# A change to a kernel

A Trainium2 kernel in raw Bass. Each change is traced through the code before it is run; then its result is given, and at the end why.

## The inputs

The reference program's inputs, by name, type and shape:

~~~text
x: float32 [6250, 256]
src: int32 [106250]
dst: int32 [106250]
edge_attr_2: float32 [106250, 2]
edge_attr_256: float32 [106250, 256]
L0_gnn_Wq: float32 [256, 256]
L0_gnn_bq: float32 [256]
L0_gnn_Wk: float32 [256, 256]
L0_gnn_bk: float32 [256]
L0_gnn_Wv: float32 [256, 256]
L0_gnn_bv: float32 [256]
L0_gnn_We: float32 [256, 256]
L0_gnn_Ws: float32 [256, 256]
L0_gnn_bs: float32 [256]
L1_gnn_W_forward: float32 [64, 256]
L1_gnn_W_reverse: float32 [64, 256]
L1_gnn_attn_forward: float32 [1, 4, 64]
~~~

## The kernel

This version passes the check below.

~~~python
from contextlib import ExitStack
import concourse.bass as bass
from concourse import mybir
P = 128
N, E, D = 6250, 106250, 256
NT = (N + P - 1) // P
NPAD = NT * P
LAST_NODES = N - (NT - 1) * P
G = 8
ROWS = G * P
STEP = ROWS - 1
NG = (E - 1 + STEP - 1) // STEP
LAST_ROWS = E - (NG - 1) * STEP
PAD_DST = 8191.0
FAR = -1e38
TABW = 264
MSGW = TABW + 1
ALL_ROUNDS = ROWS // P
assert NG <= P and LAST_ROWS < ROWS and NG % 2 == 0
RANK, DIDX, END, DIR0, DIR1 = range(5)
NF = 5
ALU = mybir.AluOpType
ACT = mybir.ActivationFunctionType
AX = mybir.AxisListType
F32 = mybir.dt.float32
I32 = mybir.dt.int32
def at_least(eng, sem, value):
    if isinstance(value, int) and value <= 0:
        return
    eng.wait_ge(sem, value)
def hold(eng, sem, value, passed):
    at_least(eng, sem, value)
    if not isinstance(value, int):
        eng.sem_inc(passed, 1)
def sweep(eng, body, first, last, stop):
    for i in range(first):
        body(i, i % 2)
    with eng.Fori(first // 2, last // 2) as turn_:
        body(turn_ * 2, 0)
        body(turn_ * 2 + 1, 1)
    for i in range(last, stop):
        body(i, i % 2)
def uses(g, parity, per_use):
    return (g - parity) * (per_use // 2) + per_use
class Scope:
    def __init__(self, nc, ctx):
        self.nc, self.ctx = nc, ctx
    def sb(self, name, shape, dt=F32):
        return self.ctx.enter_context(self.nc.sbuf_tensor(name, shape, dt))
    def ps(self, name, shape):
        return self.ctx.enter_context(self.nc.psum_tensor(name, shape, F32))
    def sem(self, name):
        return self.ctx.enter_context(self.nc.semaphore(name))
def prepare_edges(nc, keep, src, dst, edge_attr_2, pen_d, tab0, tab1):
    with ExitStack() as ctx:
        m = Scope(nc, ctx)
        srci, dsti = m.sb("srci", [P, ROWS], I32), m.sb("dsti", [P, ROWS], I32)
        srcf, dstf, dstc = m.sb("srcf", [P, ROWS]), m.sb("dstf", [P, ROWS]), m.sb("dstc", [P, ROWS])
        dirs = m.sb("dirs", [P, ROWS, 2])
        cut = m.sb("cut", [P, ROWS + 1])
        pen = m.sb("pen", [P, ROWS + 1])
        rank, didx = m.sb("rank", [P, ROWS]), m.sb("didx", [P, ROWS])
        empty = m.sb("empty", [P, 2, TABW])
        topf, topi = m.sb("topf", [1, 2]), keep["top"]
        pt = [m.ps(f"pt{b}", [P, 512]) for b in range(2)]
        s_clear, s_load, s_cols, s_pen = m.sem("s_clear"), m.sem("s_load"), m.sem("s_cols"), m.sem("s_pen")
        s_cut, s_id, s_tr, s_ev = m.sem("s_cut"), m.sem("s_id"), m.sem("s_tr"), m.sem("s_ev")
        s_top, s_empty, s_tab = m.sem("s_top"), m.sem("s_empty"), m.sem("s_tab")
        ident, metaf, metai = keep["ident"], keep["metaf"], keep["metai"]
        floats = {RANK: rank[:, :], DIDX: didx[:, :], END: cut[:, 1:ROWS + 1],
                  DIR0: dirs[:, :, 0], DIR1: dirs[:, :, 1]}
        jobs = []
        for half in range(2):
            for k, a in floats.items():
                out = metaf[:, :, k * G + 4 * half:k * G + 4 * half + 4].rearrange("p g t -> p t g")
                jobs.append((a, half, out))
            for k, a in ((0, srcf[:, :]), (1, dstc[:, :])):
                out = metai[:, :, 4 * half:4 * half + 4, k].rearrange("p g t -> p t g")
                jobs.append((a, half, out))
        block = ctx.enter_context(nc.Block())
        @block.sync
        def _(sp):
            sp.wait_ge(s_clear, 3)
            for flat, tile, w in ((src, srci[:, :], 1), (dst, dsti[:, :], 1),
                                  (edge_attr_2.rearrange("e c -> (e c)"), dirs[:, :, :].rearrange("p r c -> p (r c)"), 2)):
                rows = bass.AP(tensor=flat.tensor, offset=0, ap=[[STEP * w, NG - 1], [1, ROWS * w]])
                sp.dma_start(tile[0:NG - 1, :], rows).then_inc(s_load, 16)
                tail = flat[(NG - 1) * STEP * w:E * w].rearrange("(a b) -> a b", a=1)
                sp.dma_start(tile[NG - 1:NG, 0:LAST_ROWS * w], tail).then_inc(s_load, 16)
            sp.wait_ge(s_empty, 2)
            for k, tab in enumerate((tab0, tab1)):
                sp.dma_start(tab.rearrange("(p t) d -> p t d", p=P),
                             empty[:, k, :].unsqueeze(1).to_broadcast([P, NT, TABW])).then_inc(s_tab, 16)
            sp.wait_ge(s_cols, 1)
            sp.dma_start(pen_d, pen[0:NG, :]).then_inc(s_pen, 16)
            sp.wait_ge(s_pen, 16)
            sp.wait_ge(s_tab, 32)
        @block.gpsimd
        def _(pool):
            pool.memset(ident[:, :], 0.0).then_inc(s_id, 1)
            pool.wait_ge(s_id, 1)
            pool.affine_select(out=ident[:, :], in_=ident[:, :], compare_op=ALU.not_equal, fill=1.0,
                               base=0, pattern=[[-1, P]], channel_multiplier=1).then_inc(s_id, 1)
            pool.iota(keep["iotai"][:, :], pattern=[[1, ROWS]], base=0, channel_multiplier=0).then_inc(s_id, 1)
        @block.vector
        def _(v):
            v.memset(srci[:, :], 0).then_inc(s_clear, 1)
            v.memset(dsti[:, :], int(PAD_DST)).then_inc(s_clear, 1)
            v.memset(dirs[:, :, :], 0.0).then_inc(s_clear, 1)
            v.memset(empty[:, :, :], 0.0).then_inc(s_empty, 1)
            v.wait_ge(s_empty, 1)
            v.memset(empty[:, 1, 260:TABW], FAR).then_inc(s_empty, 1)
            v.memset(cut[:, 0:1], 0.0)
            v.memset(cut[:, ROWS:ROWS + 1], 0.0)
            v.wait_ge(s_id, 3)
            v.tensor_copy(keep["iota"][:, :], keep["iotai"][:, :])
            v.wait_ge(s_load, 96)
            v.tensor_copy(srcf[:, :], srci[:, :])
            v.tensor_copy(dstf[:, :], dsti[:, :]).then_inc(s_cut, 1)
            v.wait_ge(s_cut, 1)
            v.tensor_tensor(cut[:, 1:ROWS], dstf[:, 0:ROWS - 1], dstf[:, 1:ROWS], ALU.not_equal)
            v.tensor_scalar(dstc[:, :], dstf[:, :], float(N - 1), None, ALU.min).then_inc(s_cut, 1)
            v.wait_ge(s_cut, 2)
            v.tensor_scalar(pen[:, :], cut[:, :], FAR, None, ALU.mult)
            v.tensor_tensor_scan(rank[:, ::-1], cut[:, ROWS:0:-1], cut[:, ROWS:0:-1], 0.0, ALU.add, ALU.max)
            v.scalar_tensor_tensor(out=didx[:, :], in0=dstf[:, :], scalar=-PAD_DST, in1=cut[:, 1:ROWS + 1],
                                   op0=ALU.add, op1=ALU.mult).then_inc(s_cols, 1)
            for n, (_, _, out) in enumerate(jobs):
                v.wait_ge(s_tr, n + 1)
                v.tensor_copy(out, pt[n % 2][:, 0:4 * NG].rearrange("p (t g) -> p t g", t=4)).then_inc(s_ev, 1)
            v.wait_ge(s_tr, len(jobs) + 1)
            v.tensor_reduce(topf[:, 0:1], pt[0][0:1, 0:NG], AX.X, ALU.max).then_inc(s_top, 1)
            v.wait_ge(s_top, 1)
            v.tensor_copy(topi[:, :], topf[:, 0:1]).then_inc(s_top, 1)
        @block.tensor
        def _(pe):
            pe.wait_ge(s_id, 2)
            pe.wait_ge(s_cols, 1)
            for n, (a, half, _) in enumerate(jobs):
                at_least(pe, s_ev, n - 1)
                for t in range(4):
                    lo = (4 * half + t) * P
                    last = pe.transpose(pt[n % 2][:, t * NG:(t + 1) * NG], a[0:NG, lo:lo + P], ident[0:NG, 0:NG])
                last.then_inc(s_tr, 1)
            pe.wait_ge(s_ev, len(jobs))
            pe.transpose(pt[0][0:1, 0:NG], rank[0:NG, 0:1], ident[0:NG, 0:NG]).then_inc(s_tr, 1)
def norm_steps(v, i, b, x, st, mv, nrm, q):
    v.bn_stats(st[b][:, :], x).then_inc(q["stats"], 1)
    hold(v, q["stats"], i + 1, q["passed"])
    v.bn_aggr(mv[b][:, :], st[b][:, :]).then_inc(q["mv"], 1)
    v.wait_ge(q["root"], i + 1)
    v.reciprocal(nrm[b][:, 0:1], nrm[b][:, 2:3]).then_inc(q["recip"], 1)
    v.wait_ge(q["recip"], i + 1)
    v.scalar_tensor_tensor(out=nrm[b][:, 1:2], in0=mv[b][:, 0:1], scalar=-1.0, in1=nrm[b][:, 0:1],
                           op0=ALU.mult, op1=ALU.mult).then_inc(q["nrm"], 1)
def norm_relu(a, i, b, x, h, mv, nrm, eps, q):
    a.wait_ge(q["mv"], i + 1)
    a.activation(nrm[b][:, 2:3], mv[b][:, 1:2], ACT.Sqrt, bias=eps[:, 0:1]).then_inc(q["root"], 1)
    a.wait_ge(q["nrm"], i + 1)
    at_least(a, q["turned"], i - 1)
    a.activation(h[b][:, :], x, ACT.Relu, bias=nrm[b][:, 1:2], scale=nrm[b][:, 0:1]).then_inc(q["h"], 1)
def turn(pe, i, b, h, hps, ident, q):
    pe.wait_ge(q["h"], i + 1)
    at_least(pe, q["hT"], i - 1)
    for k in range(2):
        last = pe.transpose(hps[b][:, k * P:(k + 1) * P], h[b][:, k * P:(k + 1) * P], ident[:, :])
    last.then_inc(q["turned"], 1)
def project_nodes(nc, keep, x, Wq, bq, Wk, bk, Wv, bv, Ws, bs, q_d, kv_d, skip_d):
    with ExitStack() as ctx:
        m = Scope(nc, ctx)
        W = m.sb("Wqkvs", [P, 2, 4 * D])
        bias = m.sb("bias4", [P, 4 * D])
        xt = [m.sb(f"xt{b}", [P, D]) for b in range(2)]
        h = [m.sb(f"h{b}", [P, D]) for b in range(2)]
        hT = [m.sb(f"hT{b}", [P, D]) for b in range(2)]
        res = [m.sb(f"res{b}", [P, 4 * D]) for b in range(2)]
        st = [m.sb(f"st{b}", [P, 6]) for b in range(2)]
        mv = [m.sb(f"mv{b}", [P, 2]) for b in range(2)]
        nrm = [m.sb(f"nrm{b}", [P, 3]) for b in range(2)]
        eps = m.sb("eps", [P, 1])
        hps = [m.ps(f"hps{b}", [P, 512]) for b in range(2)]
        proj = [m.ps(f"proj{b}", [P, 4 * D]) for b in range(2)]
        q = {n: m.sem(f"n0_{n}") for n in ("passed", "stats", "mv", "root", "recip", "nrm", "h", "turned", "hT", "proj", "sum",
                                           "res", "w", "scaled", "eps")}
        s_x = [m.sem(f"n0_x{b}") for b in range(2)]
        s_out = [m.sem(f"n0_out{b}") for b in range(2)]
        ident = keep["ident"]
        block = ctx.enter_context(nc.Block())
        @block.sync
        def _(sp):
            for n, (w, b_) in enumerate(((Wq, bq), (Wk, bk), (Wv, bv), (Ws, bs))):
                sp.dma_start(W[:, :, n * D:(n + 1) * D], w.rearrange("(k p) n -> p k n", p=P)).then_inc(q["w"], 16)
                sp.dma_start(bias[:, n * D:(n + 1) * D],
                             b_.rearrange("(a n) -> a n", a=1).to_broadcast([P, D])).then_inc(q["w"], 16)
            def load(i, b):
                at_least(sp, q["res"], i - 1)
                if isinstance(i, int) and i == NT - 1:
                    sp.dma_start(xt[b][0:LAST_NODES, :], x[i * P:N, :]).then_inc(s_x[b], 16)
                else:
                    sp.dma_start(xt[b][:, :], x[bass.ds(i * P, P), :]).then_inc(s_x[b], 16)
            def store(i, b):
                sp.wait_ge(q["res"], i + 1)
                rows = bass.ds(i * P, P)
                sp.dma_start(q_d[rows, :], res[b][:, 0:D]).then_inc(s_out[b], 16)
                sp.dma_start(kv_d[rows, :], res[b][:, D:3 * D]).then_inc(s_out[b], 16)
                sp.dma_start(skip_d[rows, :], res[b][:, 3 * D:]).then_inc(s_out[b], 16)
            load(0, 0)
            load(1, 1)
            def both(i, b):
                store(i, b)
                if not isinstance(i, int) or i + 2 < NT:
                    load(i + 2, b)
            sweep(sp, both, 2, NT - 3, NT)
            for b in range(2):
                sp.wait_ge(s_out[b], 48 * ((NT + 1 - b) // 2))
        @block.vector
        def _(v):
            v.memset(eps[:, :], 1e-5).then_inc(q["eps"], 1)
            v.wait_ge(q["w"], 128)
            v.tensor_scalar(W[:, :, 0:D], W[:, :, 0:D], 32.0 ** -0.5, None, ALU.mult)
            v.tensor_scalar(bias[:, 0:D], bias[:, 0:D], 32.0 ** -0.5, None, ALU.mult).then_inc(q["scaled"], 1)
            v.wait_ge(q["scaled"], 1)
            def norm(i, b):
                v.wait_ge(s_x[b], uses(i, b, 16))
                norm_steps(v, i, b, xt[b][:, :], st, mv, nrm, q)
            def finish(i, b):
                v.wait_ge(q["proj"], i + 1)
                if not (isinstance(i, int) and i < 2):
                    v.wait_ge(s_out[b], uses(i, b, 48) - 48)
                for k in range(2):
                    last = v.tensor_tensor(res[b][:, k * 512:(k + 1) * 512], proj[b][:, k * 512:(k + 1) * 512],
                                           bias[:, k * 512:(k + 1) * 512], ALU.add)
                last.then_inc(q["sum"], 1)
                v.wait_ge(q["sum"], i + 1)
                v.tensor_tensor(res[b][:, 3 * D:], res[b][:, 3 * D:], xt[b][:, :], ALU.add).then_inc(q["res"], 1)
            def step(i, b):
                if not (isinstance(i, int) and i >= NT):
                    norm(i, b)
                if not (isinstance(i, int) and i < 1):
                    finish(i - 1, 1 - b)
            sweep(v, step, 4, NT - 1, NT + 1)
        @block.scalar
        def _(a):
            a.wait_ge(q["eps"], 1)
            def step(i, b):
                a.wait_ge(s_x[b], uses(i, b, 16))
                norm_relu(a, i, b, xt[b][:, :], h, mv, nrm, eps, q)
                a.wait_ge(q["turned"], i + 1)
                at_least(a, q["proj"], i - 1)
                a.activation(hT[b][:, :], hps[b][:, 0:D], ACT.Copy).then_inc(q["hT"], 1)
            sweep(a, step, 2, NT - 1, NT)
        @block.tensor
        def _(pe):
            pe.wait_ge(q["scaled"], 1)
            def step(i, b):
                turn(pe, i, b, h, hps, ident, q)
                pe.wait_ge(q["hT"], i + 1)
                at_least(pe, q["sum"], i - 1)
                for n in range(2):
                    for k in range(2):
                        last = pe.matmul(proj[b][:, n * 512:(n + 1) * 512], hT[b][:, k * P:(k + 1) * P],
                                         W[:, k, n * 512:(n + 1) * 512], start=(k == 0), stop=(k == 1))
                last.then_inc(q["proj"], 1)
            sweep(pe, step, 2, NT - 1, NT)
def edge_layer(nc, keep, layer, pen_d, tab, kv_d=None, q_d=None, edge_attr=None, We_d=None, fr_d=None):
    first = layer == 0
    H = 8 if first else 4
    C = D // 8 if first else 64
    PARTS = 4 if first else 2
    TP = G // PARTS
    FRW = 2 * (C + H)
    DEN = D
    with ExitStack() as ctx:
        m = Scope(nc, ctx)
        L = f"L{layer}_"
        two = range(2)
        if first:
            KV = [m.sb(f"{L}KV{b}", [P, G, 2 * D]) for b in two]
            Q = [m.sb(f"{L}Q{b}", [P, G, D]) for b in two]
            ea = [m.sb(f"{L}ea{b}", [P, G, D]) for b in two]
            eaT = [m.sb(f"{L}eaT{b}", [P, 4 * P]) for b in two]
            We = m.sb(f"{L}We", [P, 2, D])
            VAL = [m.sb(f"{L}VE{b}", [P, G, D]) for b in two]
            T = [m.ps(f"{L}T{b}", [P, 512]) for b in two]
            Ep = [m.ps(f"{L}E{b}", [P, 512]) for b in two]
        else:
            FR = [m.sb(f"{L}FR{b}", [P, G, FRW]) for b in two]
            VAL = [m.sb(f"{L}M{b}", [P, G, C + H]) for b in two]
        idx = [m.sb(f"{L}idx{b}", [P, G, 2], I32) for b in two]
        alpha = [m.sb(f"{L}alpha{b}", [P, G, H]) for b in two]
        pen = [m.sb(f"{L}pen{b}", [H, ROWS + 1]) for b in two]
        fwd = m.sb(f"{L}fwd", [H, ROWS])
        top = [m.sb(f"{L}top{b}", [H, ROWS]) for b in two]
        dif = [m.sb(f"{L}dif{b}", [H, ROWS + 1]) for b in two]
        far = m.sb(f"{L}far", [H, 1])
        wgt = [m.sb(f"{L}wgt{b}", [P, (G + 1) * H]) for b in two]
        msg = [m.sb(f"{L}msg{b}", [P, G, MSGW]) for b in two]
        mask = [m.sb(f"{L}mask{b}", [P, G, P]) for b in two]
        O = [m.sb(f"{L}O{b}", [P, TABW]) for b in two]
        node = [m.sb(f"{L}node{b}", [P, 1], I32) for b in two]
        opened = [m.sb(f"{L}open{b}", [1, DEN + H]) for b in two]
        carry = [m.sb(f"{L}carry{b}", [1, DEN + H]) for b in two]
        turned = m.ps(f"{L}aT", [P, ROWS])
        back = m.ps(f"{L}back", [P, 512])
        Op = m.ps(f"{L}Op", [P, 512])
        names = ["passed", "kj", "ve", "prod", "alpha", "fwd", "top", "dif", "aT", "back", "wgt", "row0", "den", "mx", "msg",
                 "mask", "carry", "sum", "rows", "idx", "t", "tT", "e", "scaled", "setup", "we"]
        s = {n: m.sem(L + n) for n in names}
        s_in = [[m.sem(f"{L}in{b}_{p}") for p in range(PARTS)] for b in two]
        s_ea = [m.sem(f"{L}ea_in{b}") for b in two]
        s_pen = [m.sem(f"{L}pen_in{b}") for b in two]
        s_put = [m.sem(f"{L}put{b}") for b in two]
        per_part = 16 * TP * (2 if first else 1)
        ident, metaf, metai, iota = keep["ident"], keep["metaf"], keep["metai"], keep["iota"]
        need_rounds = keep["top"]
        block = ctx.enter_context(nc.Block())
        def choose(eng, program):
            most = eng.value_load(need_rounds[0:1, 0:1])
            with eng.If(most < P):
                program(1)
            with eng.Else():
                program(ALL_ROUNDS)
        def live(i):
            return not isinstance(i, int) or 0 <= i < NG
        @block.sync
        def _(sp):
            if first:
                sp.dma_start(We[:, :, :], We_d.rearrange("(k p) n -> p k n", p=P)).then_inc(s["we"], 16)
            def step(i, b):
                if first:
                    at_least(sp, s["t"], 4 * (i - 1))
                    if isinstance(i, int) and i == NG - 1:
                        full = LAST_ROWS // P
                        lo = i * STEP
                        sp.dma_start(ea[b][:, 0:full, :], edge_attr[lo:lo + full * P, :].rearrange("(t p) d -> p t d", p=P)
                                     ).then_inc(s_ea[b], 16)
                        sp.dma_start(ea[b][0:LAST_ROWS % P, full, :], edge_attr[lo + full * P:E, :]).then_inc(s_ea[b], 16)
                    else:
                        sp.dma_start(ea[b][:, :, :], edge_attr[bass.ds(i * STEP, ROWS), :].rearrange(
                            "(t p) d -> p t d", p=P)).then_inc(s_ea[b], 16)
                at_least(sp, s["top"], i - 1)
                sp.dma_start(pen[b][:, :], pen_d[bass.ds(i, 1), :].to_broadcast([H, ROWS + 1])).then_inc(s_pen[b], 16)
            sweep(sp, step, 4, NG - 2, NG)
        @block.gpsimd
        def _(pool):
            def program(rounds):
                lag = 4 if rounds == 1 else 2
                def gather(i, b, p):
                    t0 = p * TP
                    hold(pool, s["alpha"], PARTS * (i - 2) + p + 1, s["passed"])
                    pool.tensor_copy(idx[b][:, t0:t0 + TP, :], metai[:, i, t0:t0 + TP, :]).then_inc(s["idx"], 1)
                    hold(pool, s["idx"], PARTS * i + p + 1, s["passed"])
                    for t in range(t0, t0 + TP):
                        if first:
                            pool.indirect_dma_start(out=KV[b][:, t, :], out_offset=None, in_=kv_d,
                                                    in_offset=bass.IndirectOffsetOnAxis(ap=idx[b][:, t, 0:1], axis=0)
                                                    ).then_inc(s_in[b][p], 16)
                            pool.indirect_dma_start(out=Q[b][:, t, :], out_offset=None, in_=q_d,
                                                    in_offset=bass.IndirectOffsetOnAxis(ap=idx[b][:, t, 1:2], axis=0)
                                                    ).then_inc(s_in[b][p], 16)
                        else:
                            pool.indirect_dma_start(out=FR[b][:, t, :], out_offset=None, in_=fr_d,
                                                    in_offset=bass.IndirectOffsetOnAxis(ap=idx[b][:, t, 0:1], axis=0)
                                                    ).then_inc(s_in[b][p], 16)
                def put(g, b):
                    for r in range(rounds):
                        c = b if rounds == 1 else r % 2
                        hold(pool, s["rows"], rounds * g + r + 1, s["passed"])
                        pool.indirect_dma_start(out=tab, out_offset=bass.IndirectOffsetOnAxis(ap=node[c][:, 0:1], axis=0),
                                                in_=O[c][:, :], in_offset=None, bounds_check=N - 1, oob_is_err=False
                                                ).then_inc(s_put[c], 16)
                def step(i, b):
                    for p in range(PARTS):
                        if live(i):
                            gather(i, b, p)
                        if p == PARTS // 2 - 1 and live(i - lag):
                            put(i - lag, b)
                sweep(pool, step, 4, NG - 2, NG + lag)
                for c in range(2):
                    pool.wait_ge(s_put[c], 16 * rounds * NG // 2)
            choose(pool, program)
        @block.tensor
        def _(pe):
            if first:
                pe.wait_ge(s["we"], 16)
            def program(rounds):
                def attr_turn(i, b, p):
                    n = 4 * i + p
                    if p == 0:
                        pe.wait_ge(s_ea[b], uses(i, b, 16) + (16 if isinstance(i, int) and i == NG - 1 else 0))
                    at_least(pe, s["tT"], n - 1)
                    for u in range(2):
                        for k in range(2):
                            last = pe.transpose(T[p % 2][:, (2 * u + k) * P:(2 * u + k + 1) * P],
                                                ea[b][:, 2 * p + u, k * P:(k + 1) * P], ident[:, :])
                    last.then_inc(s["t"], 1)
                def attr_project(i, b, p):
                    n = 4 * i + p
                    pe.wait_ge(s["tT"], n + 1)
                    at_least(pe, s["ve"], n - 1)
                    for u in range(2):
                        for k in range(2):
                            last = pe.matmul(Ep[p % 2][:, u * D:(u + 1) * D], eaT[p % 2][:, (2 * u + k) * P:(2 * u + k + 1) * P],
                                             We[:, k, :], start=(k == 0), stop=(k == 1))
                    last.then_inc(s["e"], 1)
                def attrs(i, b, p):
                    if not first or not live(i):
                        return
                    if p < 3:
                        attr_turn(i, b, p + 1)
                    elif live(i + 1):
                        attr_turn(i + 1, 1 - b, 0)
                    attr_project(i, b, p)
                def scores_turn(g, b):
                    pe.wait_ge(s["alpha"], PARTS * (g + 1))
                    at_least(pe, s["dif"], g)
                    for t in range(G):
                        last = pe.transpose(turned[0:H, t * P:(t + 1) * P], alpha[b][:, t, :], ident[:, :])
                    last.then_inc(s["aT"], 1)
                def scores_back(g, b):
                    hold(pe, s["wgt"] if first else s["mx"], g, s["passed"])
                    hold(pe, s["dif"], g + 1, s["passed"])
                    for t in range(G):
                        pe.transpose(back[:, t * H:(t + 1) * H], dif[b][:, t * P:(t + 1) * P], ident[0:H, 0:H])
                    pe.transpose(back[0:1, G * H:(G + 1) * H], dif[b][:, ROWS:ROWS + 1], ident[0:H, 0:H]
                                 ).then_inc(s["back"], 1)
                def run_sums(g, b):
                    pe.wait_ge(s["msg"], g + 1)
                    pe.wait_ge(s["den"], g + 1)
                    for r in range(rounds):
                        c = b if rounds == 1 else r % 2
                        pe.wait_ge(s["mask"], rounds * g + r + 1)
                        at_least(pe, s["rows"], rounds * g + r)
                        for t in range(G):
                            last = pe.matmul(Op[:, 0:MSGW], mask[c][:, t, :], msg[b][:, t, :], start=(t == 0),
                                             stop=(t == G - 1))
                            if t == 0 and not (isinstance(g, int) and g == 0):
                                pe.wait_ge(s["carry"], g)
                                pe.matmul(Op[:, 0:DEN + H], mask[c][0:1, 0, :], carry[b][:, :], start=False, stop=False)
                        last.then_inc(s["sum"], 1)
                def step(i, b):
                    attrs(i, b, 0)
                    if live(i - 1):
                        scores_turn(i - 1, 1 - b)
                    attrs(i, b, 1)
                    if live(i - 2):
                        run_sums(i - 2, b)
                    attrs(i, b, 2)
                    if live(i - 1):
                        scores_back(i - 1, 1 - b)
                    attrs(i, b, 3)
                if first:
                    attr_turn(0, 0, 0)
                sweep(pe, step, 4, NG - 2, NG + 2)
            choose(pe, program)
        @block.scalar
        def _(a):
            def program(rounds):
                def attr_copy(i, b, p):
                    n = 4 * i + p
                    a.wait_ge(s["t"], n + 1)
                    at_least(a, s["e"], n - 1)
                    a.activation(eaT[p % 2][:, :], T[p % 2][:, :], ACT.Copy).then_inc(s["tT"], 1)
                def weights(g, b):
                    a.wait_ge(s["back"], g + 1)
                    at_least(a, s["msg"], g - 1)
                    at_least(a, s["carry"], g - 2)
                    a.activation(wgt[b][:, 0:G * H], back[:, 0:G * H], ACT.Exp)
                    a.activation(wgt[b][0:1, G * H:], back[0:1, G * H:(G + 1) * H], ACT.Exp).then_inc(s["wgt"], 1)
                def side_columns(g, b):
                    at_least(a, s["sum"], rounds * (g - 1))
                    a.activation(msg[b][:, :, TABW:MSGW], metaf[:, g, DIDX * G:(DIDX + 1) * G].unsqueeze(2), ACT.Copy)
                    a.wait_ge(s["wgt"], g + 1)
                    at_least(a, s["row0"], g)
                    a.activation(msg[b][:, :, DEN:DEN + H], wgt[b][:, 0:G * H].rearrange("p (t h) -> p t h", h=H),
                                 ACT.Copy).then_inc(s["den"], 1)
                def rows(g, b):
                    for r in range(rounds):
                        c = b if rounds == 1 else r % 2
                        n = rounds * g + r
                        a.wait_ge(s["sum"], n + 1)
                        if rounds == 1:
                            if not (isinstance(g, int) and g < 2):
                                a.wait_ge(s_put[c], uses(g, b, 16) - 16)
                        else:
                            at_least(a, s_put[c], 16 * (4 * g + r // 2))
                        if r == 0:
                            at_least(a, s["carry"], g - 1)
                            a.activation(opened[b][:, :], Op[0:1, 0:DEN + H], ACT.Copy)
                        a.activation(node[c][:, :], Op[:, TABW:MSGW], ACT.Copy, bias=PAD_DST)
                        a.activation(O[c][:, :], Op[:, 0:TABW], ACT.Copy).then_inc(s["rows"], 1)
                def step(i, b):
                    if first and live(i):
                        attr_copy(i, b, 0)
                        attr_copy(i, b, 1)
                    if live(i - 2):
                        rows(i - 2, b)
                    if first and live(i):
                        attr_copy(i, b, 2)
                    if live(i - 1):
                        weights(i - 1, 1 - b)
                    if first and live(i):
                        attr_copy(i, b, 3)
                    if live(i - 1):
                        side_columns(i - 1, 1 - b)
                sweep(a, step, 4, NG - 2, NG + 2)
            if first:
                assert DEN + H == TABW
            choose(a, program)
        @block.vector
        def _(v):
            v.memset(far[:, :], FAR).then_inc(s["setup"], 1)
            v.wait_ge(s["setup"], 1)
            def program(rounds):
                def form0(i, b, p):
                    n, ts = 4 * i + p, slice(2 * p, 2 * p + 2)
                    e = Ep[p % 2][:, :].rearrange("p (t d) -> p t d", t=2)
                    v.wait_ge(s["e"], n + 1)
                    v.wait_ge(s_in[b][p], uses(i, b, per_part))
                    v.tensor_tensor(KV[b][:, ts, 0:D], KV[b][:, ts, 0:D], e, ALU.add).then_inc(s["kj"], 1)
                    at_least(v, s["msg"], i - 1)
                    v.tensor_tensor(VAL[b][:, ts, :], KV[b][:, ts, D:], e, ALU.add).then_inc(s["ve"], 1)
                    v.wait_ge(s["kj"], n + 1)
                    v.tensor_tensor(Q[b][:, ts, :], Q[b][:, ts, :], KV[b][:, ts, 0:D], ALU.mult).then_inc(s["prod"], 1)
                    v.wait_ge(s["prod"], n + 1)
                    at_least(v, s["aT"], i - 1)
                    v.tensor_reduce(alpha[b][:, ts, :], Q[b][:, ts, :].rearrange("p t (h c) -> p t h c", c=C),
                                    AX.X, ALU.add).then_inc(s["alpha"], 1)
                def form1(i, b, p):
                    n, ts, w = 2 * i + p, slice(p * TP, p * TP + TP), C + H
                    v.wait_ge(s_in[b][p], uses(i, b, per_part))
                    for k, d in enumerate((DIR0, DIR1)):
                        part = FR[b][:, ts, k * w:(k + 1) * w]
                        amount = metaf[:, i, d * G + p * TP:d * G + p * TP + TP].unsqueeze(2).to_broadcast([P, TP, w])
                        last = v.tensor_tensor(part, part, amount, ALU.mult)
                    last.then_inc(s["prod"], 1)
                    v.wait_ge(s["prod"], n + 1)
                    at_least(v, s["msg"], i - 1)
                    v.tensor_tensor(VAL[b][:, ts, :], FR[b][:, ts, 0:w], FR[b][:, ts, w:], ALU.add).then_inc(s["ve"], 1)
                    v.wait_ge(s["ve"], n + 1)
                    at_least(v, s["aT"], i - 1)
                    at_least(v, s["mx"], i - 1)
                    sc = VAL[b][:, ts, C:]
                    v.scalar_tensor_tensor(out=alpha[b][:, ts, :], in0=sc, scalar=0.2, in1=sc, op0=ALU.mult,
                                           op1=ALU.max).then_inc(s["alpha"], 1)
                def scans(g, b):
                    before = far[:, 0:1] if isinstance(g, int) and g == 0 else top[1 - b][:, STEP:ROWS]
                    v.wait_ge(s_pen[b], uses(g, b, 16))
                    v.wait_ge(s["aT"], g + 1)
                    at_least(v, s["top"], g)
                    v.tensor_tensor_scan(fwd[:, :], pen[b][:, 0:ROWS], turned[0:H, :], before, ALU.add, ALU.max
                                         ).then_inc(s["fwd"], 1)
                    v.wait_ge(s["fwd"], g + 1)
                    v.tensor_tensor_scan(top[b][:, ::-1], pen[b][:, ROWS:0:-1], fwd[:, ::-1], FAR, ALU.add, ALU.max
                                         ).then_inc(s["top"], 1)
                    v.wait_ge(s["top"], g + 1)
                    at_least(v, s["back"], g - 1)
                    v.tensor_tensor(dif[b][:, ROWS:ROWS + 1], before, top[b][:, 0:1], ALU.subtract)
                    v.tensor_tensor(dif[b][:, 0:ROWS], turned[0:H, :], top[b][:, :], ALU.subtract).then_inc(s["dif"], 1)
                def masks(g, b):
                    for r in range(rounds):
                        c = b if rounds == 1 else r % 2
                        n = rounds * g + r
                        at_least(v, s["sum"], n - 1)
                        for t in range(G):
                            last = v.tensor_scalar(mask[c][:, t, :], iota[:, r * P:(r + 1) * P],
                                                   metaf[:, g, RANK * G + t:RANK * G + t + 1], None, ALU.is_equal)
                        last.then_inc(s["mask"], 1)
                def carried(g, b):
                    if isinstance(g, int) and g == 0:
                        return
                    v.wait_ge(s["rows"], rounds * (g - 1) + 1)
                    v.wait_ge(s["wgt"], g + 1)
                    at_least(v, s["sum"], rounds * (g - 1))
                    f = wgt[b][0:1, G * H:(G + 1) * H]
                    v.tensor_tensor(carry[b][:, 0:DEN].rearrange("p (h c) -> p h c", c=C),
                                    opened[1 - b][:, 0:DEN].rearrange("p (h c) -> p h c", c=C),
                                    f.unsqueeze(2).to_broadcast([1, H, C]), ALU.mult)
                    v.tensor_tensor(carry[b][:, DEN:], opened[1 - b][:, DEN:], f, ALU.mult).then_inc(s["carry"], 1)
                def messages(g, b):
                    v.wait_ge(s["wgt"], g + 1)
                    if not (isinstance(g, int) and g == 0):
                        v.memset(wgt[b][0:1, 0:H], 0.0).then_inc(s["row0"], 1)
                        v.wait_ge(s["row0"], g)
                    at_least(v, s["sum"], rounds * (g - 1))
                    w4 = wgt[b][:, 0:G * H].rearrange("p (t h) -> p t h", h=H).unsqueeze(3).to_broadcast([P, G, H, C])
                    v.wait_ge(s["ve"], PARTS * (g + 1))
                    if first:
                        val = VAL[b][:, :, :].rearrange("p t (h c) -> p t h c", c=C)
                    else:
                        val = VAL[b][:, :, 0:C].unsqueeze(2).to_broadcast([P, G, H, C])
                        ends = metaf[:, g, END * G:(END + 1) * G].unsqueeze(2).to_broadcast([P, G, H])
                        mx = msg[b][:, :, DEN + H:DEN + 2 * H]
                        v.tensor_tensor(mx, alpha[b][:, :, :], back[:, 0:G * H].rearrange("p (t h) -> p t h", h=H),
                                        ALU.subtract).then_inc(s["mx"], 1)
                        v.wait_ge(s["mx"], g + 1)
                        v.tensor_tensor(mx, mx, ends, ALU.mult)
                    v.tensor_tensor(msg[b][:, :, 0:DEN].rearrange("p t (h c) -> p t h c", c=C), val, w4, ALU.mult
                                    ).then_inc(s["msg"], 1)
                form = form0 if first else form1
                def step(i, b):
                    at = 0
                    def parts(n):
                        nonlocal at
                        for p in range(at, min(at + n, PARTS)):
                            if live(i):
                                form(i, b, p)
                        at += n
                    parts(1)
                    if live(i - 2):
                        masks(i - 2, b)
                        carried(i - 2, b)
                    parts(1 if first else 0)
                    if live(i - 1):
                        scans(i - 1, 1 - b)
                    parts(PARTS)
                    if live(i - 1):
                        messages(i - 1, 1 - b)
                sweep(v, step, 4, NG - 2, NG + 2)
            choose(v, program)
def between(nc, keep, skip_d, tab0, Wf, Wr, attn, x1_d, fr_d):
    H, C = 8, 32
    F, H1 = 64, 4
    FW = F + H1
    with ExitStack() as ctx:
        m = Scope(nc, ctx)
        two = range(2)
        wrows = m.sb("wrows", [F, 2, D])
        arow = m.sb("arow", [H1, F])
        acol = m.sb("acol", [F, H1])
        W = m.sb("Wfr", [P, 2, 2 * FW])
        A = [m.sb(f"b_A{b}", [P, TABW]) for b in two]
        X = [m.sb(f"b_X{b}", [P, D]) for b in two]
        h = [m.sb(f"b_h{b}", [P, D]) for b in two]
        hT = [m.sb(f"b_hT{b}", [P, D]) for b in two]
        den = [m.sb(f"b_den{b}", [P, H]) for b in two]
        fr = [m.sb(f"b_fr{b}", [P, 2 * FW]) for b in two]
        st = [m.sb(f"b_st{b}", [P, 6]) for b in two]
        mv = [m.sb(f"b_mv{b}", [P, 2]) for b in two]
        nrm = [m.sb(f"b_nrm{b}", [P, 3]) for b in two]
        eps = m.sb("b_eps", [P, 1])
        hps = [m.ps(f"b_hps{b}", [P, 512]) for b in two]
        proj = [m.ps(f"b_proj{b}", [P, 512]) for b in two]
        wps = m.ps("wps", [P, 512])
        q = {n: m.sem(f"n1_{n}") for n in ("passed", "stats", "mv", "root", "recip", "nrm", "h", "turned", "hT", "proj", "fr",
                                           "w", "eps", "den", "inv", "scaled", "x1", "prep", "preped")}
        s_in = [m.sem(f"n1_in{b}") for b in two]
        s_x1 = [m.sem(f"n1_x1{b}") for b in two]
        s_fr = [m.sem(f"n1_frout{b}") for b in two]
        ident = keep["ident"]
        block = ctx.enter_context(nc.Block())
        @block.sync
        def _(sp):
            for n, w in enumerate((Wf, Wr)):
                sp.dma_start(wrows[:, n, :], w).then_inc(q["w"], 16)
            sp.dma_start(arow[:, :], attn.rearrange("a h f -> (a h) f")).then_inc(q["w"], 16)
            def load(i, b):
                at_least(sp, q["h"], i - 1)
                if not (isinstance(i, int) and i < 2):
                    sp.wait_ge(s_x1[b], uses(i, b, 16) - 16)
                sp.dma_start(A[b][:, :], tab0[bass.ds(i * P, P), :]).then_inc(s_in[b], 16)
                sp.dma_start(X[b][:, :], skip_d[bass.ds(i * P, P), :]).then_inc(s_in[b], 16)
            def store(i, b):
                sp.wait_ge(q["x1"], i + 1)
                sp.dma_start(x1_d[bass.ds(i * P, P), :], X[b][:, :]).then_inc(s_x1[b], 16)
                sp.wait_ge(q["fr"], i + 1)
                sp.dma_start(fr_d[bass.ds(i * P, P), :], fr[b][:, :]).then_inc(s_fr[b], 16)
            load(0, 0)
            load(1, 1)
            def both(i, b):
                store(i, b)
                if not isinstance(i, int) or i + 2 < NT:
                    load(i + 2, b)
            sweep(sp, both, 2, NT - 3, NT)
            for b in two:
                sp.wait_ge(s_x1[b], 16 * ((NT + 1 - b) // 2))
                sp.wait_ge(s_fr[b], 16 * ((NT + 1 - b) // 2))
        @block.vector
        def _(v):
            v.memset(eps[:, :], 1e-5).then_inc(q["eps"], 1)
            v.wait_ge(q["prep"], 1)
            v.tensor_copy(acol[:, :], wps[0:F, 0:H1]).then_inc(q["preped"], 1)
            v.wait_ge(q["prep"], 2)
            v.tensor_copy(W[:, :, :].rearrange("p k n -> p (k n)"), wps[:, 0:4 * FW]).then_inc(q["preped"], 1)
            def step(i, b):
                v.wait_ge(s_in[b], uses(i, b, 32))
                v.tensor_scalar(den[b][:, :], A[b][:, D:D + H], 1e-16, None, ALU.add).then_inc(q["den"], 1)
                v.wait_ge(q["den"], i + 1)
                v.reciprocal(den[b][:, :], den[b][:, :]).then_inc(q["inv"], 1)
                v.wait_ge(q["inv"], i + 1)
                acc = A[b][:, 0:D].rearrange("p (h c) -> p h c", c=C)
                v.tensor_tensor(acc, acc, den[b][:, :].unsqueeze(2).to_broadcast([P, H, C]), ALU.mult
                                ).then_inc(q["scaled"], 1)
                v.wait_ge(q["scaled"], i + 1)
                v.tensor_tensor(X[b][:, :], X[b][:, :], A[b][:, 0:D], ALU.add).then_inc(q["x1"], 1)
                v.wait_ge(q["x1"], i + 1)
                norm_steps(v, i, b, X[b][:, :], st, mv, nrm, q)
            sweep(v, step, 2, NT - 1, NT)
        @block.scalar
        def _(a):
            a.wait_ge(q["eps"], 1)
            def step(i, b):
                norm_relu(a, i, b, X[b][:, :], h, mv, nrm, eps, q)
                a.wait_ge(q["turned"], i + 1)
                at_least(a, q["proj"], i - 1)
                a.activation(hT[b][:, :], hps[b][:, 0:D], ACT.Copy).then_inc(q["hT"], 1)
                a.wait_ge(q["proj"], i + 1)
                if not (isinstance(i, int) and i < 2):
                    a.wait_ge(s_fr[b], uses(i, b, 16) - 16)
                a.activation(fr[b][:, :], proj[b][:, 0:2 * FW], ACT.Copy).then_inc(q["fr"], 1)
            sweep(a, step, 2, NT - 1, NT)
        @block.tensor
        def _(pe):
            pe.wait_ge(q["w"], 48)
            pe.transpose(wps[0:F, 0:H1], arow[:, :], ident[0:H1, 0:H1]).then_inc(q["prep"], 1)
            pe.wait_ge(q["preped"], 1)
            for k in range(2):
                for n in range(2):
                    at = (2 * k + n) * FW
                    half = wrows[:, n, k * P:(k + 1) * P]
                    pe.transpose(wps[:, at:at + F], half, ident[0:F, 0:F])
                    last = pe.matmul(wps[:, at + F:at + FW], half, acol[:, :], start=True, stop=True)
            last.then_inc(q["prep"], 1)
            pe.wait_ge(q["preped"], 2)
            def step(i, b):
                turn(pe, i, b, h, hps, ident, q)
                pe.wait_ge(q["hT"], i + 1)
                at_least(pe, q["fr"], i - 1)
                for k in range(2):
                    last = pe.matmul(proj[b][:, 0:2 * FW], hT[b][:, k * P:(k + 1) * P], W[:, k, :],
                                     start=(k == 0), stop=(k == 1))
                last.then_inc(q["proj"], 1)
            sweep(pe, step, 2, NT - 1, NT)
def finish(nc, keep, x1_d, tab1, out):
    H, C = 4, 64
    with ExitStack() as ctx:
        m = Scope(nc, ctx)
        two = range(2)
        MX = m.sb("f_MX", [P, NT, H])
        mcol = m.sb("f_mcol", [P, H])
        grow = m.sb("f_grow", [H, 1])
        diag = m.sb("f_diag", [H, H])
        ones = m.sb("f_ones", [H, P])
        gmax = m.sb("f_gmax", [P, H])
        A = [m.sb(f"f_A{b}", [P, TABW]) for b in two]
        X = [m.sb(f"f_X{b}", [P, D]) for b in two]
        R = [m.sb(f"f_R{b}", [P, D]) for b in two]
        w = [m.sb(f"f_w{b}", [P, H]) for b in two]
        f = [m.sb(f"f_f{b}", [P, H]) for b in two]
        ps = m.ps("f_ps", [P, 512])
        q = {n: m.sem(f"n2_{n}") for n in ("mx", "col", "colT", "row", "diag", "g", "gm", "ones", "sub", "exp", "den",
                                           "eps", "inv", "fac", "prod", "res")}
        s_in = [m.sem(f"n2_in{b}") for b in two]
        s_out = [m.sem(f"n2_out{b}") for b in two]
        ident = keep["ident"]
        block = ctx.enter_context(nc.Block())
        @block.sync
        def _(sp):
            with nc.allow_non_contiguous_dma(reason="four maxima per node"):
                sp.dma_start(MX[:, :, :], tab1[:, 260:TABW].rearrange("(t p) h -> p t h", p=P)).then_inc(q["mx"], 16)
            def load(i, b):
                at_least(sp, q["res"], i - 1)
                sp.dma_start(A[b][:, :], tab1[bass.ds(i * P, P), :]).then_inc(s_in[b], 16)
                sp.dma_start(X[b][:, :], x1_d[bass.ds(i * P, P), :]).then_inc(s_in[b], 16)
            def store(i, b):
                sp.wait_ge(q["res"], i + 1)
                if isinstance(i, int) and i == NT - 1:
                    sp.dma_start(out[i * P:N, :], R[b][0:LAST_NODES, :]).then_inc(s_out[b], 16)
                else:
                    sp.dma_start(out[bass.ds(i * P, P), :], R[b][:, :]).then_inc(s_out[b], 16)
            load(0, 0)
            load(1, 1)
            def both(i, b):
                store(i, b)
                if not isinstance(i, int) or i + 2 < NT:
                    load(i + 2, b)
            sweep(sp, both, 2, NT - 3, NT)
            for b in two:
                sp.wait_ge(s_out[b], 16 * ((NT + 1 - b) // 2))
        @block.tensor
        def _(pe):
            pe.wait_ge(q["col"], 1)
            pe.transpose(ps[0:H, 0:P], mcol[:, :], ident[:, :]).then_inc(q["colT"], 1)
            pe.wait_ge(q["diag"], 1)
            pe.matmul(ps[:, P:P + H], ones[:, :], diag[:, :], start=True, stop=True).then_inc(q["g"], 1)
        @block.vector
        def _(v):
            v.memset(ones[:, :], 1.0).then_inc(q["ones"], 1)
            v.wait_ge(q["mx"], 16)
            v.tensor_reduce(mcol[:, :], MX[:, :, :].rearrange("p t h -> p h t"), AX.X, ALU.max).then_inc(q["col"], 1)
            v.wait_ge(q["colT"], 1)
            v.tensor_reduce(grow[:, :], ps[0:H, 0:P], AX.X, ALU.max).then_inc(q["row"], 1)
            v.wait_ge(q["row"], 1)
            v.tensor_scalar(diag[:, :], ident[0:H, 0:H], grow[:, 0:1], None, ALU.mult).then_inc(q["diag"], 1)
            v.wait_ge(q["g"], 1)
            v.tensor_copy(gmax[:, :], ps[:, P:P + H]).then_inc(q["gm"], 1)
            v.wait_ge(q["gm"], 1)
            def step(i, b):
                v.wait_ge(s_in[b], uses(i, b, 32))
                v.tensor_tensor(w[b][:, :], A[b][:, 260:TABW], gmax[:, :], ALU.subtract).then_inc(q["sub"], 1)
                v.wait_ge(q["exp"], i + 1)
                v.tensor_tensor(f[b][:, :], A[b][:, D:D + H], w[b][:, :], ALU.mult).then_inc(q["den"], 1)
                v.wait_ge(q["den"], i + 1)
                v.tensor_scalar(f[b][:, :], f[b][:, :], 1e-10, None, ALU.add).then_inc(q["eps"], 1)
                v.wait_ge(q["eps"], i + 1)
                v.reciprocal(f[b][:, :], f[b][:, :]).then_inc(q["inv"], 1)
                v.wait_ge(q["inv"], i + 1)
                v.tensor_tensor(f[b][:, :], f[b][:, :], w[b][:, :], ALU.mult).then_inc(q["fac"], 1)
                v.wait_ge(q["fac"], i + 1)
                if not (isinstance(i, int) and i < 2):
                    v.wait_ge(s_out[b], uses(i, b, 16) - 16)
                v.tensor_tensor(R[b][:, :].rearrange("p (h c) -> p h c", c=C), A[b][:, 0:D].rearrange(
                    "p (h c) -> p h c", c=C), f[b][:, :].unsqueeze(2).to_broadcast([P, H, C]), ALU.mult
                                ).then_inc(q["prod"], 1)
                v.wait_ge(q["prod"], i + 1)
                v.tensor_tensor(R[b][:, :], R[b][:, :], X[b][:, :], ALU.add).then_inc(q["res"], 1)
            sweep(v, step, 2, NT - 1, NT)
        @block.scalar
        def _(a):
            def step(i, b):
                a.wait_ge(q["sub"], i + 1)
                a.activation(w[b][:, :], w[b][:, :], ACT.Exp).then_inc(q["exp"], 1)
            sweep(a, step, 2, NT - 1, NT)
def build(nc, x, src, dst, edge_attr_2, edge_attr_256, Wq, bq, Wk, bk, Wv, bv, We, Ws, bs, Wf, Wr, attn, out):
    def scratch(name, shape):
        return nc.dram_tensor(name, shape, F32, kind="Internal").ap()
    q_d, kv_d, skip_d = scratch("q_d", [NPAD, D]), scratch("kv_d", [NPAD, 2 * D]), scratch("skip_d", [NPAD, D])
    x1_d, fr_d = scratch("x1_d", [NPAD, D]), scratch("fr_d", [NPAD, 136])
    tab0, tab1 = scratch("tab0", [NPAD, TABW]), scratch("tab1", [NPAD, TABW])
    pen_d = scratch("pen_d", [NG, ROWS + 1])
    with ExitStack() as ctx:
        m = Scope(nc, ctx)
        keep = {
            "ident": m.sb("ident", [P, P]),
            "iotai": m.sb("iotai", [P, ROWS], I32),
            "iota": m.sb("iota", [P, ROWS]),
            "metaf": m.sb("metaf", [P, NG, NF * G]),
            "metai": m.sb("metai", [P, NG, G, 2], I32),
            "top": m.sb("most_runs", [1, 1], I32),
        }
        prepare_edges(nc, keep, src, dst, edge_attr_2, pen_d, tab0, tab1)
        project_nodes(nc, keep, x, Wq, bq, Wk, bk, Wv, bv, Ws, bs, q_d, kv_d, skip_d)
        edge_layer(nc, keep, 0, pen_d, tab0, kv_d=kv_d, q_d=q_d, edge_attr=edge_attr_256, We_d=We)
        between(nc, keep, skip_d, tab0, Wf, Wr, attn, x1_d, fr_d)
        edge_layer(nc, keep, 1, pen_d, tab1, fr_d=fr_d)
        finish(nc, keep, x1_d, tab1, out)
_INS = ["x", "src", "dst", "edge_attr_2", "edge_attr_256", "L0_gnn_Wq", "L0_gnn_bq", "L0_gnn_Wk", "L0_gnn_bk",
        "L0_gnn_Wv", "L0_gnn_bv", "L0_gnn_We", "L0_gnn_Ws", "L0_gnn_bs", "L1_gnn_W_forward", "L1_gnn_W_reverse",
        "L1_gnn_attn_forward"]
def kernel(**inputs):
    import numpy as _np
    import concourse.bacc as _bacc
    from concourse import mybir as _mybir
    from concourse.bass_utils import run_bass_kernel_spmd as _run
    nc = _bacc.Bacc("TRN2", target_bir_lowering=False, num_devices=1)
    arrays, args = {}, []
    for name in _INS:
        a = _np.ascontiguousarray(inputs[name])
        arrays[f"in_{name}_dram"] = a
        args.append(nc.dram_tensor(f"in_{name}_dram", a.shape, _mybir.dt.from_np(a.dtype), kind="ExternalInput").ap())
    args.append(nc.dram_tensor("out_0_dram", [N, D], F32, kind="ExternalOutput").ap())
    build(nc, *args)
    r = _run(nc, [arrays], core_ids=[0])
    return r.results[0]["out_0_dram"]
~~~

## The check

Each version is built for the chip and then run in the instruction-level simulator with its race detector on. The run must end, and the outputs must be finite and agree with the reference within bounds. A version can fail by a data race, a semaphore race, a deadlock, NaN or inf, wrong values, a read of memory that it has not written, or a refusal by the build. The simulator fills memory that was never written with NaN and refuses most reads of bytes that still belong to an earlier tile.

## Change 1, to the kernel above

~~~diff
--- before.py
+++ after.py
@@ -316,7 +316,7 @@
         block = ctx.enter_context(nc.Block())
         def choose(eng, program):
             most = eng.value_load(need_rounds[0:1, 0:1])
-            with eng.If(most < P):
+            with eng.If(most < 1):
                 program(1)
             with eng.Else():
                 program(ALL_ROUNDS)
@@ -608,8 +608,8 @@
                         at += n
                     parts(1)
                     if live(i - 2):
+                        carried(i - 2, b)
                         masks(i - 2, b)
-                        carried(i - 2, b)
                     parts(1 if first else 0)
                     if live(i - 1):
                         scans(i - 1, 1 - b)
~~~

### Trace

1. The diff. Hunk 1: `If(most < P)` becomes `If(most < 1)` in `choose`, so it selects between `program(1)` and `program(ALL_ROUNDS)`, 8 rounds, on Pool, PE, ACT and DVE in both layers. Hunk 2: in DVE's `step`, `carried(i - 2, b)` moves ahead of `masks(i - 2, b)`; touched are `carry`, `opened`, `wgt`, `mask`, `iota`, `metaf` and semaphores `carry`, `mask`, `sum`, `rows`, `wgt`.

2. Which branch runs? `topf` is the maximum of `rank[:, 0]`, the number of cuts in a group. With 106250 edges over 6250 nodes, a 1024-edge group holds about 60 runs, so `most` is not below 1. All four engines read the same cell and take 8 rounds. NG = ceil(106249/1023) = 104. Both programs were already emitted, so there is no new operand.

3. Does 8-round `masks` hang? For group g, round r, n = 8g+r and it waits `sum` >= n-1. At g=1, r=2 that is sum 9, which needs `run_sums(1)` round 0. That matmul waits `pe.wait_ge(s["carry"], g)` = 1. With the old order, `carried(1)` stood after `masks(1)` on DVE, a cycle. The new order has carry at 1 before the masks, so hunk 2 removes it.

4. Can `carried(g)` itself proceed? It waits `rows` >= 8(g-1)+1, `wgt` >= g+1 and `sum` >= 8(g-1). For g=1: rows 1, wgt 2, sum 0. ACT runs `rows(0)` in step 2 and `weights(1)` at step 2; DVE is in step 3. For g=50: rows 393, from step 51; wgt 51, from step 51; sum 392, group 48. All precede DVE step 52 without needing `masks(50)`.

5. Does the rest of a layer 0 step i turn over, g=i-2? PE reaches `run_sums(g)` after `attr_project(i,1)`, which wants tT 4i+2 (ACT copies 0 and 1, placed before `rows`) and ve 4i (forms of i-1). Round r wants `rows` >= 8g+r from ACT's previous round. ACT wants `s_put[c]` >= 16(4g+r//2), supplied by Pool's `put`, which follows gathers p=0,1 waiting only on alpha of group i-2. With lag 2, Pool's `put(g)` is also in step i. After round 7 ACT goes to `attr_copy(i,2)`, PE to `attrs(i,2)`, and DVE, past masks, to form 1, scans and forms 2, 3. The chain closes.

6. Layer 1 has PARTS = 2: Pool gathers part 0, puts, then gathers part 1. DVE needs only `form1(i,0)` before `carried` and `masks`; part 1 comes after `scans`. `form1(i,0)` needs mx i-1, from `messages(i-2)` in step i-1. No cycle.

7. Are buffers reused early? `mask[c]` for n waits sum n-1, covering round n-2, its previous user. `Op` is rewritten after `rows` >= n; ACT reads after sum n+1. `O[c]`, `node[c]` wait for every earlier put of that slot: four per group, so 4g+r//2. `carry[b]` waits sum 8(g-1), all rounds of g-2. `opened[b]` at r=0 waits carry g-1, whose reader was `carried(g-1)`. `msg[b]` waits sum 8(g-1). `wgt[b]` waits carry g-2. The moved `carried` has its own waits and borrowed none from `masks`.

8. Final put count: each slot gets 4·104 puts, 6656; the wait is 16·8·104//2 = 6656. Each put is waited in full before its slot is reused, so no increments mix there.

9. Are values right? The reverse scan gives the last run rank 0 and the first run the highest. `opened` comes from round 0 row 0, correct. `mask[c][0:1, 0, :]` is one-hot only in the round holding the first edge's rank, so carry is added once and zero elsewhere. `iota` is filled for all 1024 columns. Rounds 1–7 are mostly empty: `Op` is zero, `node` is 8191 > N-1, and rows are dropped by `bounds_check`. Whether a put with every row dropped still increments its semaphore the Trainium skill does not say; the code relies on it.

10. PSUM: the Trainium skill's PSUM page warns that TensorE writing while another engine reads one bank and quadrant raises a collision. `Op` alternates strictly PE then ACT by `sum` and `rows`, so none. `start=(t == 0)` opens each round and carry adds after it.

11. No fault is met. The riskiest access is `run_sums` reading `carry` while DVE sits in `masks`; `carried` now preceding `masks`, with `wait_ge(s["carry"], g)`, closes it. What remains is longer run time and fully dropped puts. Forecast: the version passes.

Verdict before the run: it passes the check (chance of passing: 85 in 100).

### Result

The version passed the check.

## Why change 1 passed

A near version deadlocked:

~~~text
DeadlockException: Deadlock detected!
simulate(): machine quiescent with 49 timeline(s) still parked — deadlock:
  core 0 I-12311: parked on SemWait { wait: SyncWait { sync_type: semaphore, id: 136, ant_name: Some("L0_top"), wait_mode: sem_ge_reg, wait_value: None, wait_reg: Some("SP_tmp_610") }, receive_overhead_ns: 0 }
  core 0 I-1529: parked on SemWait { wait: SyncWait { sync_type: semaphore, id: 148, ant_name: Some("L0_rows"), wait_mode: sem_ge_imm, wait_value: Some(9), wait_reg: None }, receive_overhead_ns: 8 }
[cut]
~~~

From that version to this one:

~~~diff
--- before.py
+++ after.py
@@ -609,6 +609,6 @@
                     parts(1)
                     if live(i - 2):
+                        carried(i - 2, b)
                         masks(i - 2, b)
-                        carried(i - 2, b)
                     parts(1 if first else 0)
                     if live(i - 1):
~~~

The likeliest break was eight-round mask production waiting on matmuls that need a later DVE product. `choose` takes the Else side: the last group has 881 real edges and pads of 8191, so it has at least one cut, `most` is at least 1 and `most < 1` fails.

In that branch `masks(1)`, round 2, has n = 10 and waits `sum` >= 9. That count is the last matmul of `run_sums(1)` round 0, which first needs `pe.wait_ge(s["carry"], g)` with g = 1. Here `carried(i - 2, b)` precedes `masks(i - 2, b)`, so the carry exists; its own waits for group 1 are `rows` 1, `wgt` 2 and `sum` 0.

The near version has the opposite order, closing the cycle. Its message names `L0_rows` at 9, likely Pool's `put` for group 1, round 0, and `L0_top` through `SP_tmp_610`, SP starved of later scans. The cut message does not show the PE and DVE waits.

The original kernel also had masks first. `most < P` selected one round there, where `masks(g)` waits only `sum` g-1, already supplied by older groups. Its eight-round branch held the cycle but was not taken; the near version is that kernel with `most < 1`, which takes it. The deciding rule is the code's semaphore counts and per-engine order.

The trace in hindsight. The forecast was right. Step 3 decided it: round 2 of group 1 needs `sum` 9, that needs carry 1, and the moved call supplies it first. Step 4 properly checks that the moved call can itself proceed.

Step 5 is false in "waiting only on alpha of group i-2": `gather` also holds on `s["idx"]`, at `PARTS * i + p + 1`, after Pool's own copy. That adds no cycle.

Step 2 rested on an average of about 60 runs; the pads of the last group settle the branch from the code. Step 9's doubt about a put with all rows dropped is settled for the simulator by this pass, since the final waits count every put. It settles nothing about the chip.

To carry over. When a branch change raises the rounds per group, recount waits for rounds past the buffer depth, and check that every operand the consuming matmul needs from the waiting engine is produced ahead of that engine's wait.
